# Layer-1 message loop on the Vector engine: one-hot masks and degree sums formed one chunk ahead, with the column index row held in PSUM

A Trainium2 kernel in raw Bass, reviewed for correctness before it was run.

## The reference

~~~python
import numpy as np
import jax
import jax.numpy as jnp
def _softmax(x, axis=-1):
    return jax.nn.softmax(x, axis=axis)
def _gelu(x):
    return jax.nn.gelu(x, approximate=True)
def _silu(x):
    return jax.nn.silu(x)
def _sigmoid(x):
    return jax.nn.sigmoid(x)
def _layernorm(x, axis=-1, eps=1e-05):
    m = jnp.mean(x, axis=axis, keepdims=True)
    v = jnp.var(x, axis=axis, keepdims=True)
    return (x - m) / jnp.sqrt(v + eps)
def _scatter_add(tgt, idx, src, axis=0):
    return tgt.at[idx].add(src)
def _segment_sum(src, seg, n):
    return jax.ops.segment_sum(src, seg, n)
kernel_name = 'mk_gnn_resnorm_d2_gnn_r8_be14cf'
def setup_inputs(seed: int=0):
    np.random.seed(seed)
    _w = jnp.asarray
    def _rec_inputs():
        import jax
        import jax.numpy as jnp
        _gk = jax.random.key(seed)
        x = -0.000202 + 1 * jax.random.normal(jax.random.fold_in(_gk, 1), (6250, 128), jnp.float32)
        src = jax.random.randint(jax.random.fold_in(_gk, 2), (100000,), 0, 6250, jnp.int32)
        dst = jax.random.randint(jax.random.fold_in(_gk, 3), (100000,), 0, 6250, jnp.int32)
        _o = jnp.argsort(dst, stable=True)
        src = src[_o]
        dst = dst[_o]
        edge_attr_16 = 0.000196303 + 1.00016 * jax.random.normal(jax.random.fold_in(_gk, 11), (100000, 16), jnp.float32)
        return (x, src, dst, edge_attr_16)
    x, src, dst, edge_attr_16 = _rec_inputs()
    def _L0_gnn_setup():
        import jax, jax.numpy as jnp
        import numpy as np
        N_NODES = 6250
        N_EDGES = 200000
        D = 128
        H = 8
        DH = D // H
        FF = 512
        EPS = 1e-05
        def _layer_norm(x, g, b):
            mu = jnp.mean(x, axis=-1, keepdims=True)
            var = jnp.mean(jnp.square(x - mu), axis=-1, keepdims=True)
            return (x - mu) * jax.lax.rsqrt(var + EPS) * g + b
        key = jax.random.key(seed)
        ks = jax.random.split(key, 12)
        s = 0.05
        X = jax.random.normal(ks[0], (N_NODES, D), dtype=jnp.float32)
        edge_index = jax.random.randint(ks[1], (2, N_EDGES), 0, N_NODES, dtype=jnp.int64)
        return {'X': X, 'edge_index': edge_index, 'Wq': jax.random.normal(ks[2], (D, D), dtype=jnp.float32) * s, 'Wk': jax.random.normal(ks[3], (D, D), dtype=jnp.float32) * s, 'Wv': jax.random.normal(ks[4], (D, D), dtype=jnp.float32) * s, 'W0': jax.random.normal(ks[5], (D, D), dtype=jnp.float32) * s, 'ln1_g': jnp.ones((D,), dtype=jnp.float32), 'ln1_b': jnp.zeros((D,), dtype=jnp.float32), 'fc1_w': jax.random.normal(ks[6], (D, FF), dtype=jnp.float32) * s, 'fc1_b': jnp.zeros((FF,), dtype=jnp.float32), 'fc2_w': jax.random.normal(ks[7], (FF, D), dtype=jnp.float32) * s, 'fc2_b': jnp.zeros((D,), dtype=jnp.float32), 'ln2_g': jnp.ones((D,), dtype=jnp.float32), 'ln2_b': jnp.zeros((D,), dtype=jnp.float32)}
    _L0_gnn_all = _L0_gnn_setup()
    _L0_gnn_in = {k: v for k, v in _L0_gnn_all.items() if k in ('Wq', 'Wk', 'Wv', 'W0', 'ln1_g', 'ln1_b', 'fc1_w', 'fc1_b', 'fc2_w', 'fc2_b', 'ln2_g', 'ln2_b')}
    del _L0_gnn_all
    def _L1_gnn_setup():
        import jax, jax.numpy as jnp
        import numpy as np
        N = 6250
        IN_DIM = 128
        OUT_DIM = 128
        EA_DIM = 16
        REQ_DIM = 16
        E_TOTAL = 200000
        def _directional_msg(x, src, dst, edge_attr, req, W1, b1, W2, b2, n_nodes):
            x_j = x[src]
            req_e = jnp.broadcast_to(req, (src.shape[0], req.shape[-1]))
            m = jnp.concatenate([x_j, edge_attr, req_e], axis=-1)
            h = jax.nn.relu(m @ W1 + b1) @ W2 + b2
            return jax.ops.segment_sum(h, dst, num_segments=n_nodes)
        key = jax.random.key(seed)
        ks = jax.random.split(key, 16)
        cat_dim = IN_DIM + EA_DIM + REQ_DIM
        s = 0.02
        return {'x': jax.random.normal(ks[0], (N, IN_DIM), dtype=jnp.float32), 'edge_index': jax.random.randint(ks[1], (2, E_TOTAL), 0, N, dtype=jnp.int32), 'edge_attr': jax.random.normal(ks[2], (E_TOTAL, EA_DIM), dtype=jnp.float32), 'req_emb': jax.random.normal(ks[3], (1, REQ_DIM), dtype=jnp.float32), 'W1f': jax.random.normal(ks[4], (cat_dim, OUT_DIM), dtype=jnp.float32) * s, 'b1f': jnp.zeros((OUT_DIM,), dtype=jnp.float32), 'W2f': jax.random.normal(ks[5], (OUT_DIM, OUT_DIM), dtype=jnp.float32) * s, 'b2f': jnp.zeros((OUT_DIM,), dtype=jnp.float32), 'W1b': jax.random.normal(ks[6], (cat_dim, OUT_DIM), dtype=jnp.float32) * s, 'b1b': jnp.zeros((OUT_DIM,), dtype=jnp.float32), 'W2b': jax.random.normal(ks[7], (OUT_DIM, OUT_DIM), dtype=jnp.float32) * s, 'b2b': jnp.zeros((OUT_DIM,), dtype=jnp.float32), 'Wu': jax.random.normal(ks[8], (OUT_DIM, OUT_DIM), dtype=jnp.float32) * s, 'bu': jnp.zeros((OUT_DIM,), dtype=jnp.float32), 'eps': jnp.zeros((1,), dtype=jnp.float32)}
    _L1_gnn_all = _L1_gnn_setup()
    _L1_gnn_in = {k: v for k, v in _L1_gnn_all.items() if k in ('req_emb', 'W1f', 'b1f', 'W2f', 'b2f', 'W1b', 'b1b', 'W2b', 'b2b', 'Wu', 'bu', 'eps')}
    del _L1_gnn_all
    return {'x': x, 'src': src, 'dst': dst, 'edge_attr_16': edge_attr_16, 'L0_gnn_Wq': _L0_gnn_in['Wq'], 'L0_gnn_Wk': _L0_gnn_in['Wk'], 'L0_gnn_Wv': _L0_gnn_in['Wv'], 'L0_gnn_W0': _L0_gnn_in['W0'], 'L0_gnn_ln1_g': _L0_gnn_in['ln1_g'], 'L0_gnn_ln1_b': _L0_gnn_in['ln1_b'], 'L0_gnn_fc1_w': _L0_gnn_in['fc1_w'], 'L0_gnn_fc1_b': _L0_gnn_in['fc1_b'], 'L0_gnn_fc2_w': _L0_gnn_in['fc2_w'], 'L0_gnn_fc2_b': _L0_gnn_in['fc2_b'], 'L0_gnn_ln2_g': _L0_gnn_in['ln2_g'], 'L0_gnn_ln2_b': _L0_gnn_in['ln2_b'], 'L1_gnn_req_emb': _L1_gnn_in['req_emb'], 'L1_gnn_W1f': _L1_gnn_in['W1f'], 'L1_gnn_b1f': _L1_gnn_in['b1f'], 'L1_gnn_W2f': _L1_gnn_in['W2f'], 'L1_gnn_b2f': _L1_gnn_in['b2f'], 'L1_gnn_W1b': _L1_gnn_in['W1b'], 'L1_gnn_b1b': _L1_gnn_in['b1b'], 'L1_gnn_W2b': _L1_gnn_in['W2b'], 'L1_gnn_b2b': _L1_gnn_in['b2b'], 'L1_gnn_Wu': _L1_gnn_in['Wu'], 'L1_gnn_bu': _L1_gnn_in['bu'], 'L1_gnn_eps': _L1_gnn_in['eps']}
def reference(x, src, dst, edge_attr_16, L0_gnn_Wq, L0_gnn_Wk, L0_gnn_Wv, L0_gnn_W0, L0_gnn_ln1_g, L0_gnn_ln1_b, L0_gnn_fc1_w, L0_gnn_fc1_b, L0_gnn_fc2_w, L0_gnn_fc2_b, L0_gnn_ln2_g, L0_gnn_ln2_b, L1_gnn_req_emb, L1_gnn_W1f, L1_gnn_b1f, L1_gnn_W2f, L1_gnn_b2f, L1_gnn_W1b, L1_gnn_b1b, L1_gnn_W2b, L1_gnn_b2b, L1_gnn_Wu, L1_gnn_bu, L1_gnn_eps):
    import jax
    import jax.numpy as jnp
    def _L0_gnn_ref(X, edge_index, Wq, Wk, Wv, W0, ln1_g, ln1_b, fc1_w, fc1_b, fc2_w, fc2_b, ln2_g, ln2_b):
        import jax, jax.numpy as jnp
        import numpy as np
        N_NODES = 6250
        N_EDGES = 200000
        D = 128
        H = 8
        DH = D // H
        FF = 512
        EPS = 1e-05
        def _layer_norm(x, g, b):
            mu = jnp.mean(x, axis=-1, keepdims=True)
            var = jnp.mean(jnp.square(x - mu), axis=-1, keepdims=True)
            return (x - mu) * jax.lax.rsqrt(var + EPS) * g + b
        N = X.shape[0]
        src = edge_index[0]
        dst = edge_index[1]
        q = (X @ Wq).reshape(N, H, DH)
        k = (X @ Wk).reshape(N, H, DH)
        v = (X @ Wv).reshape(N, H, DH)
        scores = jnp.einsum('ehd,ehd->eh', q[dst], k[src]) / jnp.sqrt(jnp.float32(DH))
        m = jax.ops.segment_max(scores, dst, num_segments=N)
        ex = jnp.exp(scores - m[dst])
        denom = jax.ops.segment_sum(ex, dst, num_segments=N)
        alpha = ex / (denom[dst] + 1e-09)
        agg = jax.ops.segment_sum(alpha[:, :, None] * v[src], dst, num_segments=N)
        embedding = agg.reshape(N, D) @ W0
        h1 = _layer_norm(X + embedding, ln1_g, ln1_b)
        ff = jax.nn.relu(h1 @ fc1_w + fc1_b) @ fc2_w + fc2_b
        return _layer_norm(h1 + ff, ln2_g, ln2_b)
    def _L1_gnn_ref(x, edge_index, edge_attr, req_emb, W1f, b1f, W2f, b2f, W1b, b1b, W2b, b2b, Wu, bu, eps):
        import jax, jax.numpy as jnp
        import numpy as np
        N = 6250
        IN_DIM = 128
        OUT_DIM = 128
        EA_DIM = 16
        REQ_DIM = 16
        E_TOTAL = 200000
        def _directional_msg(x, src, dst, edge_attr, req, W1, b1, W2, b2, n_nodes):
            x_j = x[src]
            req_e = jnp.broadcast_to(req, (src.shape[0], req.shape[-1]))
            m = jnp.concatenate([x_j, edge_attr, req_e], axis=-1)
            h = jax.nn.relu(m @ W1 + b1) @ W2 + b2
            return jax.ops.segment_sum(h, dst, num_segments=n_nodes)
        n_nodes = x.shape[0]
        E = edge_index.shape[1] // 2
        req = req_emb.reshape(1, -1)
        x_self = x
        src_f, dst_f = (edge_index[0, :E], edge_index[1, :E])
        src_b, dst_b = (edge_index[0, E:], edge_index[1, E:])
        h_in = _directional_msg(x, src_f, dst_f, edge_attr[:E], req, W1f, b1f, W2f, b2f, n_nodes)
        h_out = _directional_msg(x, src_b, dst_b, edge_attr[E:], req, W1b, b1b, W2b, b2b, n_nodes)
        h = (1.0 + eps) * x_self + h_in + h_out
        return jax.nn.relu(h @ Wu + bu)
    edge_index = jnp.stack([src, dst])
    x = _layernorm(x + _L0_gnn_ref(x, edge_index, L0_gnn_Wq, L0_gnn_Wk, L0_gnn_Wv, L0_gnn_W0, L0_gnn_ln1_g, L0_gnn_ln1_b, L0_gnn_fc1_w, L0_gnn_fc1_b, L0_gnn_fc2_w, L0_gnn_fc2_b, L0_gnn_ln2_g, L0_gnn_ln2_b), axis=-1)
    x = _layernorm(x + _L1_gnn_ref(x, edge_index, edge_attr_16, L1_gnn_req_emb, L1_gnn_W1f, L1_gnn_b1f, L1_gnn_W2f, L1_gnn_b2f, L1_gnn_W1b, L1_gnn_b1b, L1_gnn_W2b, L1_gnn_b2b, L1_gnn_Wu, L1_gnn_bu, L1_gnn_eps), axis=-1)
    return x
_drawn_inputs = setup_inputs
def setup_inputs(seed=0):
    import zlib
    import numpy as np
    out = dict(_drawn_inputs(seed))
    spreads = {'L0_gnn_ln1_g': (1.0, 0.2),
     'L0_gnn_ln1_b': (0.0, 0.1),
     'L0_gnn_fc1_b': (0.0, 0.1),
     'L0_gnn_fc2_b': (0.0, 0.1),
     'L0_gnn_ln2_g': (1.0, 0.2),
     'L0_gnn_ln2_b': (0.0, 0.1),
     'L1_gnn_b1f': (0.0, 0.286),
     'L1_gnn_b2f': (0.0, 0.1),
     'L1_gnn_b1b': (0.0, 0.434),
     'L1_gnn_b2b': (0.0, 0.1),
     'L1_gnn_bu': (0.0, 0.1)}
    factors = {'edge_attr_16': 7.416, 'L0_gnn_Wq': 4.043, 'L0_gnn_Wk': 4.015}
    for name, (base, spread) in spreads.items():
        noise = np.random.default_rng([zlib.crc32(name.encode()), seed]).standard_normal(out[name].shape)
        drawn = base * np.exp(spread * noise) if base else spread * noise
        out[name] = jnp.asarray(drawn.astype(out[name].dtype))
    for name, factor in factors.items():
        out[name] = (out[name] * factor).astype(out[name].dtype)
    return out
~~~

## The kernel before

This version passed the check below.

Parts that the change does not touch are left out, as marked.

~~~python
from contextlib import ExitStack
import concourse.bass as bass
from concourse import mybir
F32 = mybir.dt.float32
BF16 = mybir.dt.bfloat16
I32 = mybir.dt.int32
ALU = mybir.AluOpType
ACT = mybir.ActivationFunctionType
AX_X = mybir.AxisListType.X
ds = bass.ds
P = 128
N = 6250
D = 128
E = 100000
H = 8
DH = D // H
FF = 512
FC = FF // P
EA = 16
HALF = E // 2
EPS = 1e-5
BIG = 1e30
NT = 125
TILES = N // NT
GRP = 5
GROUPS = TILES // GRP
assert TILES * NT == N and GROUPS * GRP == TILES
AW = DH + 1
RW = H * AW
QKV = 3 * D
W = P
G = 14
CH = G * P
NW = N + W
PIECES = ((0, 4), (4, 3), (7, 4), (11, 3))
NP_ = len(PIECES)
PVA = 7
HW = H * G
RING = 4
TE = 112
NB0 = -(-E // CH)
ALL0 = (NB0 + 1) * CH
DB = CH + 2
DC = G + 2
ITERS0 = -(-(NB0 + N // W - RING) // RING)
assert RING * ITERS0 + RING + 4 <= TE <= P
BLK = -(-HALF // CH)
NB = 2 * BLK
# ... lines 49 to 54 left out
EG = 7
KE = EG * EA
KR = KE - EA
EN = EG * D
NE = G // EG
MAGIC = 1.5 * 2 ** 23
FAR = 1e5
BASE = 8
EP, EQ = 125, 400
def gnn_kernel(nc, x, src, dst, ea, wq, wk, wv, w0, ln1g, ln1b, fc1w, fc1b, fc2w, fc2b, ln2g, ln2b,
               req, w1f, b1f, w2f, b2f, w1b, b1b, w2b, b2b, wu, bu, eps, out):
    with ExitStack() as ctx:
        def dram(name, shape, dt):
            return nc.dram_tensor(name, shape, dt, kind="Internal").ap()
        def sb(name, shape, dt=F32):
            return ctx.enter_context(nc.sbuf_tensor(name, shape, dt))
        def sem(name):
            return ctx.enter_context(nc.semaphore(name))
# ... lines 73 to 84 left out
        xs = sb("xs", [P, TILES * D])
        nodes = sb("nodes", [P, NW])
        ident = sb("ident", [P, P])
        iota_row = sb("iota_row", [P, P])
        iota_col = sb("iota_col", [P, 1])
        ones = sb("ones", [P, P])
# ... lines 91 to 102 left out
        eps_ln = sb("eps_ln", [P, 1])
        tab_sb = [sb(f"tab_sb{l}", [1, 5 * TE], I32) for l in range(2)]
        iters_sb = sb("iters_sb", [1, 4], I32)
        nj = [sb(f"nj{l}", [P, TE]) for l in range(2)]
# ... lines 107 to 112 left out
        ARENA = 32864
# ... lines 114 to 146 left out
        av = carve(D)
        uc = carve(2)
        small = top[0]
        hot0 = RING * G * 2 * D + 2 * G * RW
        wqkv = carve(QKV, hot0)
        w1r = carve(2 * D)[0:EA]
        reql = carve(KE + 1)[0:EA]
        b1row = carve(2 * D)[0:1]
        reql_one = carve(KE + 1)[0:1]
        w2wu = carve(4 * D)
        assert top[0] <= hot0 + 2 * CH
        xT = carve(2 * GRP * P, 0)
        KVR = 3
        kvst = carve(KVR * GRP * QKV)
        srci = carve(2 * EQ).bitcast(I32)
        srcb = carve(EQ).bitcast(I32)
        dsti = carve(2 * EQ).bitcast(I32)
        dstf = carve(2 * EQ)
        FW = 2304
        assert FW >= ALL0 + DC - 1 - E and FW >= BASE1 - HALF
        fill = carve(FW)
        carve(0, small)
        iota_r = carve(64)
        first = carve(NB + 2)
        nch = carve(NB)
        cum = carve(NB)
        spos = carve(NB)
        hotv = carve(64)
        col = carve(8)
        tbe = carve(16)
        nTa = carve(GRP * NT, 0)
        nTh = carve(GRP * P)
        res = carve(GRP * D)
        h1 = carve(GRP * D)
        h1c = carve(2 * GRP * D)
        ffT = carve(FC * GRP * P)
        norm1 = [carve(n) for n in (GRP * 6, GRP * 2, GRP, GRP, GRP)]
        norm2 = [carve(n) for n in (GRP * 6, GRP * 2, GRP, GRP, GRP)]
        nTx = carve(GRP * P)
        res2 = carve(GRP * D)
        yst = carve(2 * GRP * 2 * D)
        middle = top[0]
        yg = carve(RING * G * D, 0)
        hot1 = carve(2 * G * W)
        hsum = carve(2 * W)
        hred = carve(7 * W)
        sel = carve(4)
        idx1 = carve(2 * G).bitcast(I32)
        dcol1 = carve(2 * G)
        dcr1 = carve(G)
        outT = carve(W)
        fout = carve(2 * D)
        norm3 = [carve(n) for n in (6, 2, 1, 1)]
        acc1 = carve(2 * NW, max(middle, top[0]))
        deg = carve(NW)
        ps = ctx.enter_context(nc.psum_tensor("ps", [P, 8 * 512], F32))
        def bank(b, n=1):
            return ps[:, b * 512:(b + n) * 512]
        s_const = sem("s_const"); s_pool = sem("s_pool")
        s_w = sem("s_w"); s_w2 = sem("s_w2"); s_w3 = sem("s_w3"); s_blk = sem("s_blk"); s_dst = sem("s_dst")
        s_x = [sem(f"s_x{k}") for k in range(GROUPS // 2)]
        s_xr = sem("s_xr")
        s_wmm = sem("s_wmm"); s_wcp = sem("s_wcp")
        s_xTp = sem("s_xTp"); s_xT = sem("s_xT"); s_kv = sem("s_kv")
        s_ca = sem("s_ca"); s_cv = sem("s_cv"); s_kvo = [sem(f"s_kvo{k}") for k in range(3)]
        s_pre = sem("s_pre"); s_d0 = sem("s_d0"); s_arr = sem("s_arr"); s_ea = sem("s_ea"); s_eac = sem("s_eac")
        s_first = [sem(f"s_first{l}") for l in range(2)]
        s_tab = sem("s_tab"); s_tabo = [sem(f"s_tabo{l}") for l in range(2)]
        s_tabi = [sem(f"s_tabi{l}") for l in range(2)]
        s_dv = sem("s_dv"); s_wq = sem("s_wq"); s_init = sem("s_init"); s_bank = sem("s_bank"); s_wu = sem("s_wu")
        s_njc = sem("s_njc")
        l_ix = [sem(f"l_ix{k}") for k in range(RING)]
        l_ld = [sem(f"l_ld{k}") for k in range(RING)]
        l_db = sem("l_db")
        l_qw = [sem(f"l_qw{k}") for k in range(2)]
        l_g = [[sem(f"l_g{u}_{k}") for k in range(NP_)] for u in range(RING)]
        l_hot = sem("l_hot"); l_sq = sem("l_sq"); l_hT = sem("l_hT"); l_q = sem("l_q"); l_prod = sem("l_prod")
        l_dif = sem("l_dif"); l_penl = sem("l_penl"); l_dcr = sem("l_dcr"); l_paq = sem("l_paq"); l_paqc = sem("l_paqc")
        l_ml = sem("l_ml"); l_lr = sem("l_lr"); l_xy = sem("l_xy"); l_cd = sem("l_cd"); l_d = sem("l_d"); l_e = sem("l_e")
        l_pva = sem("l_pva"); l_pvb = sem("l_pvb"); l_agg = sem("l_agg"); l_cur = sem("l_cur"); l_av = sem("l_av")
        l_ra = sem("l_ra"); l_avT = sem("l_avT"); l_over = sem("l_over")
        n_aT = sem("n_aT"); n_emb = sem("n_emb")
        n_v = [sem(f"n_v{k}") for k in range(3)]
        n_s = [sem(f"n_s{k}") for k in range(3)]
        n_r = [sem(f"n_r{k}") for k in range(2)]
        n_n1 = sem("n_n1")
        n_h1 = sem("n_h1"); n_hTp = sem("n_hTp")
        n_hT = sem("n_hT"); n_f1 = sem("n_f1"); n_f1s = sem("n_f1s"); n_f2 = sem("n_f2")
        n_h1c = sem("n_h1c"); n_x1 = sem("n_x1"); n_x1c = sem("n_x1c"); n_xTp = sem("n_xTp"); n_xT = sem("n_xT")
        n_y = sem("n_y"); n_ys = sem("n_ys"); n_yo = sem("n_yo"); n_yfree = sem("n_yfree")
        m_pool = sem("m_pool"); m_buf = sem("m_buf")
# ... lines 238 to 240 left out
        m_g = l_g
        m_dcr = sem("m_dcr"); m_sel = sem("m_sel"); m_hot = sem("m_hot"); m_eTp = sem("m_eTp"); m_eT = sem("m_eT"); m_u = sem("m_u")
        m_hid = sem("m_hid"); m_con = sem("m_con"); m_agg = sem("m_agg"); m_acc = sem("m_acc")
        f_o = sem("f_o"); f_r = sem("f_r"); f_x = sem("f_x"); f_tp = sem("f_tp"); f_var = sem("f_var"); f_sd = sem("f_sd")
        f_out = sem("f_out"); f_dma = sem("f_dma")
        block = ctx.enter_context(nc.Block())
        dst_halves = dst.rearrange("(h p c) -> p h c", h=2, c=EQ)
        src_halves = src.rearrange("(h p c) -> p h c", h=2, c=EQ)
        v3 = lambda a, b: a.rearrange("p (b c) -> p b c", b=b)
        acts = lambda j: j // 2 + 1
        vecs = lambda j: (j + 1) // 2
        by_tile = lambda i: nodes[:, 0:N].rearrange("f (p t) -> f t p", t=TILES)[:, ds(i * GRP, GRP), :]
        def bases(eng, *pairs):
            for s_, lag in pairs:
# ... lines 255 to 285 left out
        def _(sp):
# ... lines 287 to 290 left out
            for k in range(GROUPS // 2):
                sp.dma_start(v3(xs[:, :], TILES)[0:NT, k * span:(k + 1) * span, :], x_rows[:, k * span:(k + 1) * span, :]).then_inc(s_x[k], 16)
                if k == 0:
                    sp.dma_start(v3(xs[:, :], TILES)[NT:P, :, :], x_rows[0:P - NT, :, :]).then_inc(s_xr, 16)
            one = lambda a: a.rearrange("(a n) -> a n", a=1)
            sp.wait_ge(s_pool, 3)
            sp.dma_start(one(d0[0:1]), fill[0:1, 0:1]).then_inc(s_d0, 16)
# ... lines 298 to 300 left out
            sp.wait_ge(s_d0, 48)
            marks = lambda a: a[0:NB * CH].rearrange("(b c) -> b c", c=CH)[:, 0:1]
            sp.dma_start(firsts[0].rearrange("(b c) -> b c", c=1), marks(d0[1:1 + NB * CH]), allow_slow_non_contiguous=True).then_inc(s_first[0], 16)
            gap, tail = BASE1 - HALF, ALL1 - END1
# ... lines 305 to 308 left out
            sp.wait_ge(s_first[0], 16)
            spread = lambda l: sp.dma_start(first[:, 0:NB], firsts[l].rearrange("(a b) -> a b", a=1).to_broadcast([P, NB])).then_inc(s_first[l], 16)
            spread(0)
            sp.dma_start(one(i0[E:ALL0]), fill[2:3, 0:ALL0 - E].bitcast(I32)).then_inc(s_arr, 16)
# ... lines 313 to 329 left out
            def load_table(l):
                sp.wait_ge(s_tabo[l], 32 + 16 * l)
                sp.dma_start(tab_sb[l][:, :], tabs[l].rearrange("(a e) f -> a (e f)", a=1)).then_inc(s_tabi[l], 16)
                sp.dma_start(nj[l][:, :], negs[l].rearrange("(a e) -> a e", a=1).to_broadcast([P, TE])).then_inc(s_tabi[l], 16)
                if l:
                    sp.dma_start(way_sb[:, :], ways.rearrange("(a e) f -> a (e f)", a=1).to_broadcast([P, 2 * TE])).then_inc(s_tabi[l], 16)
            by_row = lambda t, a, n: t[0:N, :].rearrange("(p t) d -> p t d", t=TILES)[:, a:a + n, :]
            kvst_s = kvst.rearrange("p (u t d) -> p u t d", u=KVR, t=GRP)
            def store_rows(i):
# ... lines 339 to 359 left out
            sp.wait_ge(s_d0, 48)
            n0 = sp.value_load(iters_sb[0:1, 0:1], min_val=1, max_val=ITERS0)
            bases(sp, (l_dcr, 0), (l_hT, 0))
            ended = counter(sp, "ended", BASE + 1)
            picked = counter(sp, "picked", BASE - 1)
            formed = counter(sp, "formed", BASE + 3)
            asked = counter(sp, "asked", BASE + 2 * NP_)
            all_i = counter(sp, "all_i", 16)
# ... lines 368 to 370 left out
            all_l = counter(sp, "all_l", 48)
            entry0 = lambda chunk, f, top_: sp.value_load(tab_sb[0][0:1, ds(5 * chunk + f, 1)], min_val=0, max_val=top_)
            by_lane = lambda a: a.rearrange("(p g) -> p g", g=G)
            def load_index(chunk, r):
                off = entry0(chunk, 0, NB * CH)
# ... lines 376 to 380 left out
            def load_line(chunk):
                off = entry0(chunk, 0, NB * CH)
                sp.dma_start(dstb, d0[ds(off, DB)].rearrange("(a n) -> a n", a=1).to_broadcast([P, DB])).then_inc(l_db, 16)
            def load_queries(chunk, u):
                base = entry0(chunk, 1, N)
                sp.dma_start(v3(qwin, 2)[:, u, :], q_tab[ds(base, W), :]).then_inc(l_qw[u], 16)
            def sp_edges(r, new, a_, b_, c_, e_):
                if new is None:
                    return
                u = r % 2
                if b_ is not None:
                    sp.wait_ge(s_d0, 48)
                    sp.wait_ge(l_dcr, picked)
# ... lines 394 to 397 left out
                sp.wait_ge(s_d0, 48)
                sp.wait_ge(l_hT, formed)
                load_line(new + 3)
                sp.wait_ge(s_arr, 16 * 3)
                sp.wait_ge(l_q, asked)
                load_queries(new + 3, 1 - u)
                for c in (ended, picked, formed):
                    sp.reg_add(c, c, 1)
                sp.reg_add(asked, asked, NP_)
# ... lines 407 to 449 left out
            sp.wait_ge(m_buf, 4)
            n1 = sp.value_load(iters_sb[0:1, 1:2], min_val=1, max_val=ITERS1)
            spent = counter(sp, "spent", BASE + NP_)
            copied = counter(sp, "copied", BASE + 1)
# ... lines 454 to 458 left out
            def offset(chunk):
                return sp.value_load(tab_sb[1][0:1, ds(5 * chunk, 1)], min_val=0, max_val=NB * CH)
            def load_attr(chunk, u):
                off = offset(chunk)
# ... lines 463 to 467 left out
            def next_attr(chunk, u):
# ... lines 469 to 471 left out
                sp.reg_add(copied, copied, 1)
            def sp_msgs(r, new, a_, b_, c_):
                u = r % 2
                if new is not None:
                    next_attr(new + 3, 1 - u)
                    sp.wait_ge(s_eac, 32)
                    sp.wait_ge(m_hid, spent)
                    sp.wait_ge(m_dcr, prepared)
                    load_edges(new + 2, u)
                    sp.reg_add(spent, spent, NP_)
                    sp.reg_add(prepared, prepared, 1)
                if c_ is not None:
                    base = sp.value_load(tab_sb[1][0:1, ds(5 * c_ + 1, 1)], min_val=0, max_val=N - W)
                    sp.wait_ge(f_out, made)
                    sp.wait_ge(f_dma, stored)
                    sp.dma_start(out[ds(base, W), :], v3(fout, 2)[:, 1 - u, :]).then_inc(f_dma, 16)
                    sp.reg_add(made, made, 1)
                    sp.reg_add(stored, stored, 16)
# ... lines 490 to 498 left out
        def _(pool):
# ... lines 500 to 502 left out
            pool.wait_ge(s_const, 2)
            g.affine_select(out=ident[:, :], in_=ident[:, :], compare_op=ALU.not_equal, fill=1.0, base=0,
                            pattern=[[-1, P]], channel_multiplier=1).then_inc(s_const, 1)
            g.iota(iota_row[:, :], [[1, P]], base=0, channel_multiplier=0, allow_small_or_imprecise_dtypes=True).then_inc(s_const, 1)
            g.iota(iota_col[:, :], [[0, 1]], base=0, channel_multiplier=1, allow_small_or_imprecise_dtypes=True).then_inc(s_const, 1)
            g.memset(fill, 0.0).then_inc(s_pool, 1)
            pool.wait_ge(s_pool, 1)
            g.affine_select(out=fill, in_=fill, compare_op=ALU.not_equal, fill=FAR, base=-1,
                            pattern=[[0, FW]], channel_multiplier=1).then_inc(s_pool, 1)
            pool.wait_ge(s_pool, 2)
            g.memset(fill[0:1, :], -1.0).then_inc(s_pool, 1)
            g.iota(iota_r, [[RING, 64]], base=0, channel_multiplier=0, allow_small_or_imprecise_dtypes=True).then_inc(s_pool, 1)
            g.memset(eat[:, :], 0.0)
            g.memset(eaT[:, :], 1.0)
# ... lines 517 to 551 left out
            def pool_pass(new, mid, old):
                if new is not None:
                    pool.wait_ge(n_h1, new + 1)
                    g.tensor_tensor(v3(h1c[:, ds((new % 2) * (GRP * D), GRP * D)], GRP), v3(h1, GRP),
                                    rows[:, 2:3, :].to_broadcast([P, GRP, D]), ALU.add).then_inc(n_h1c, 1)
                if old is not None:
                    pool.wait_ge(n_xT, old + 1)
# ... lines 559 to 592 left out
        def _(act):
# ... lines 594 to 601 left out
            for k, t in enumerate((ln1g, ln1b, fc2b, ln2g, ln2b)):
                act.dma_start(rows[:, k, :], row(t).to_broadcast([P, D])).then_inc(s_w2, 16)
            for k, (w, b) in enumerate(((w1f, b1f), (w1b, b1b))):
                act.dma_start(w1x[:, k * D:(k + 1) * D], w[0:D, :]).then_inc(s_w2, 16)
# ... lines 606 to 609 left out
            act.dma_start(bucol[:, :], bu.rearrange("(p a) -> p a", a=1)).then_inc(s_w2, 16)
            act.dma_start(epsc[:, :], row(eps).to_broadcast([P, 1])).then_inc(s_w2, 16)
            act.wait_ge(s_blk, 3)
            for k, w in enumerate((w1f, w1b)):
# ... lines 614 to 672 left out
            def penalties(u, r):
# ... lines 674 to 676 left out
                a.activation(v3(penl, RING)[:, r, 0:HW].rearrange("p (h g) -> p h g", h=H)[:, :, 1:G],
                             steps[:, None, 1:G].to_broadcast([P, H, G - 1]), ACT.Copy, scale=-BIG).then_inc(l_penl, 1)
                act.reg_add(plus1, plus1, 1)
            def act_edges(r, new, a_, b_, c_, e_):
                u = r % 2
                if b_ is not None:
                    a.activation(v3(dcr, 2)[:, u, :], v3(dcol, RING)[:, (r + 2) % RING, 1:G + 1], ACT.Identity,
                                 bias=nj[0][:, ds(b_, 1)]).then_inc(l_dcr, 1)
                if c_ is not None:
                    a.activation(uc[:, 1 - u:2 - u], ucol[:, ds(c_, 1)], ACT.Copy)
                    act.wait_ge(l_agg, minus3)
                    a.activation(v3(cur, 2)[:, 1 - u, :], bank(5)[:, 0:RW], ACT.Copy).then_inc(l_cur, 1)
                if e_ is not None:
                    base = act.value_load(tab_sb[0][0:1, ds(5 * e_ + 1, 1)], min_val=0, max_val=N)
                    act.wait_ge(l_ra, minus4)
                    a.activation(nodes[:, ds(base, W)], bank(7)[:, 0:W], ACT.Copy).then_inc(l_avT, 1)
                if b_ is not None:
                    act.wait_ge(l_d, minus2)
# ... lines 695 to 767 left out
            def act_rows(chunk, u, before):
                act.wait_ge(m_ld[u], landed_)
                act.wait_ge(m_hot, before)
                a.activation(dcr1, v3(dcol1, 2)[:, u, :], ACT.Identity, bias=nj[1][:, ds(chunk, 1)]).then_inc(m_dcr, 1)
                a.activation(v3(sel, 2)[:, u, :], way_sb[:, ds(chunk * 2, 2)], ACT.Copy).then_inc(m_sel, 1)
            def act_attr(u, made_):
                act.wait_ge(m_eTp, made_)
                a.activation(v3(eaT, 2)[0:KE, u, :], bank(4)[0:KE, 0:NE * P], ACT.Copy).then_inc(m_eT, 1)
            def act_relu(u, k):
# ... lines 777 to 779 left out
                act.reg_add(mixed_, mixed_, 1)
            def act_msgs(r, new, a_, b_, c_):
                u = r % 2
                if new is not None:
# ... lines 784 to 792 left out
                if b_ is not None:
                    act.wait_ge(f_o, prev)
                    if c_ is not None:
                        act.wait_ge(f_tp, older)
                    a.activation(outT, bank(4)[:, NE * P:NE * P + W], ACT.Relu, bias=bucol[:, :]).then_inc(f_r, 1)
                if c_ is not None:
                    act.wait_ge(f_var, older)
                    a.activation(norm3[2], norm3[1][:, 1:2], ACT.Sqrt, bias=eps_ln[:, :]).then_inc(f_sd, 1)
                for c in (now, prev, older, third):
# ... lines 802 to 812 left out
        def _(pe):
# ... lines 814 to 867 left out
            def queries(u, k, again):
# ... lines 869 to 879 left out
                if k == NP_ - 1:
                    pe.reg_add(plus1, plus1, 1)
                    if u:
                        pe.reg_add(window, window, 16)
            def pe_edges(r, new, a_, b_, c_, e_):
                u = r % 2
                w = 1 - u
# ... lines 887 to 990 left out
            yg_s = yg.rearrange("p (u g d) -> p u g d", u=RING, g=G)
            hot1_s = hot1.rearrange("p (u g n) -> p u g n", u=2, g=G)
            def attr_T(u):
                pe.wait_ge(m_at[u], landed_)
# ... lines 995 to 997 left out
            def attr(u, j, way):
                s0, n = PIECES[j]
                k, a0 = divmod(s0, EG)
                mm(bank(j)[:, 0:n * D], eaT_s[:, u, k * P:(k + 1) * P], w1blk[:, ds(way + a0 * D, n * D)]).then_inc(m_u, 1)
            def pe_msgs(r, new, a_, b_, c_):
                u = r % 2
                w = 1 - u
                if new is not None:
                    way = pe.value_load(tab_sb[1][0:1, ds(5 * (new + 1) + 3, 1)], min_val=0, max_val=EN)
                    pe.wait_ge(m_hot, now)
                    pe.wait_ge(m_sel, now)
                    mm(bank(6 + u)[0:2, W:2 * W], v3(sel, 2)[:, u, :], v3(hsum, 2)[:, u, :])
                    for k, (s0, n) in enumerate(PIECES):
                        pe.wait_ge(m_con, piece_)
                        for t in range(s0, s0 + n):
                            last = mm(bank(6 + u)[:, 0:W], yg_s[:, r, t, :], hot1_s[:, u, t, :], start=(t == 0), stop=(t == G - 1))
                        if k == NP_ - 1:
                            last.then_inc(m_agg, 1)
# ... lines 1016 to 1019 left out
                if a_ is not None:
                    base = pe.value_load(tab_sb[1][0:1, ds(5 * a_ + 1, 1)], min_val=0, max_val=N - W)
                    pe.wait_ge(m_acc, last_)
                    if new is not None:
                        pe.wait_ge(m_eT, third)
                    to = bank(4)[:, NE * P:NE * P + W]
                    mm(to, w2u[:, 0:D], acc1[:, ds(base, W)], start=True, stop=False)
                    mm(to, w2u[:, D:2 * D], acc1[:, ds(base + NW, W)], start=False, stop=False)
                    mm(to, w2u[:, 2 * D:3 * D], nodes[:, ds(base, W)], start=False, stop=False)
                    mm(to, dbu[:, :], deg[0:2, ds(base, W)], start=False, stop=True).then_inc(f_o, 1)
                if b_ is not None:
                    pe.wait_ge(f_x, prev)
                    if c_ is not None:
                        pe.wait_ge(f_out, older)
                    tp(bank(5)[:, 0:D], outT, ident[:, :]).then_inc(f_tp, 1)
                if new is not None:
                    if u:
                        pe.reg_add(landed_, landed_, 16)
                    pe.wait_ge(m_eT, third)
                    attr_T(w)
                for c in (last_, now, prev, older, ahead, third):
                    pe.reg_add(c, c, 1)
            attr_T(0)
            way = pe.value_load(tab_sb[1][0:1, 3:4], min_val=0, max_val=EN)
            pe.wait_ge(m_eT, now)
            for j in range(NP_):
                attr(0, j, way)
# ... lines 1047 to 1052 left out
        def _(dve):
# ... lines 1054 to 1068 left out
            def chunk_table(l):
# ... lines 1070 to 1086 left out
                k = iota_col[0:rows_, :]
                c = lambda n: col[0:rows_, n:n + 1]
                which, below, off, tile, way = (c(n) for n in range(5))
                link(ts(hotv[0:rows_, 0:nv], cum[0:rows_, 0:nv], k, 0.0, ALU.is_le, ALU.add, accum_out=which))
                link(ts(hotv[0:rows_, 0:nv], iota_row[0:rows_, 0:nv], which, None, ALU.is_equal))
                link(tt(hotv[0:rows_, 0:nv], hotv[0:rows_, 0:nv], spos[0:rows_, 0:nv], ALU.mult))
                link(v.tensor_reduce(off, hotv[0:rows_, 0:nv], AX_X, ALU.add))
                link(ts(tile, k, step, None, ALU.mult))
                link(tt(off, off, tile, ALU.add))
# ... lines 1096 to 1140 left out
            dve.wait_ge(s_init, 3)
            n0 = dve.value_load(iters_sb[0:1, 0:1], min_val=1, max_val=ITERS0)
            now = counter(dve, "dve_now", BASE + 1)
            minus1 = counter(dve, "dve_minus1", BASE)
            minus2 = counter(dve, "dve_minus2", BASE - 1)
# ... lines 1146 to 1157 left out
            scan, stt = v.tensor_tensor_scan, v.scalar_tensor_tensor
            byh = lambda t: t.rearrange("p (h g) -> p h g", h=H)
            def steps(u, r):
                dve.wait_ge(s_init, 3)
# ... lines 1162 to 1174 left out
            def scores(r, k):
# ... lines 1176 to 1181 left out
                done = v.tensor_reduce(sco_s[:, r, :].rearrange("p (h g) -> p g h", h=H)[:, s0:s0 + n, :],
                                       keys.rearrange("p g (h w) -> p g h w", h=H), AX_X, ALU.add)
                if k == NP_ - 1:
                    link(done)
                dve.reg_add(piece_, piece_, 1)
            def local_max(r):
                fl, pl = mx[0], penl_s[:, r, :]
                dve.wait_ge(l_penl, now)
                link(scan(fl, pl[:, 0:HW], sco_s[:, r, :], -BIG, op0=ALU.add, op1=ALU.max))
                scan(ml_s[:, r, ::-1], pl[:, HW:0:-1], fl[:, ::-1], -BIG, op0=ALU.add, op1=ALU.max).then_inc(l_ml, 1)
# ... lines 1192 to 1209 left out
            def averages(u, r, c_):
                sums = cur_s[:, u, :].rearrange("p (h w) -> p h w", h=H)
                dve.wait_ge(l_cur, minus3)
                if not (type(c_) is int and c_ == 0):
                    dve.wait_ge(l_ra, minus4)
                    dve.wait_ge(l_avT, minus4)
                    link(stt(ctmp[0:1, :].rearrange("p (h w) -> p h w", h=H), bank(7)[0:1, W:W + RW].rearrange("p (h w) -> p h w", h=H),
                             hot_s[0:1, u, 0, 0:1], fac_s[0:1, r, :, None].to_broadcast([1, H, AW]), ALU.mult, ALU.mult))
                    link(tt(cur_s[0:1, u, :], cur_s[0:1, u, :], ctmp[0:1, :], ALU.add))
                link(ts(rden, sums[:, :, DH], 1e-9, None, ALU.add))
                link(v.reciprocal(rden, rden))
                tt(av.rearrange("p (h w) -> p h w", h=H), sums[:, :, 0:DH], rden[:, :, None].to_broadcast([P, H, DH]), ALU.mult).then_inc(l_av, 1)
            def masks(u):
                dve.wait_ge(l_dcr, minus2)
                tt(hot_s[:, u, :, :], iota_row[:, None, :].to_broadcast([P, G, P]), dcr_s[:, u, :, None].to_broadcast([P, G, P]),
                   ALU.is_equal).then_inc(l_hot, 1)
            def weighted(u, r):
                dve.wait_ge(l_e, minus2)
                for s0, s1, done in ((0, PVA, l_pva), (PVA, G, l_pvb)):
                    tt(contrib_s[:, u, s0:s1, :, 0:DH], kv_s[:, r, s0:s1, D:2 * D].rearrange("p g (h w) -> p g h w", h=H),
                       contrib_s[:, u, s0:s1, :, DH:AW].to_broadcast([P, s1 - s0, H, DH]), ALU.mult).then_inc(done, 1)
            def dve_edges(r, new, a_, b_, c_, e_):
                u = r % 2
                if new is not None:
                    scores(r, 0)
                if b_ is not None:
                    differences((r + 2) % RING)
                if new is not None:
# ... lines 1238 to 1242 left out
                if new is not None:
                    steps(1 - u, (r + 1) % RING)
                    lanes((r + 2) % RING)
                if b_ is not None:
                    masks(u)
                    weighted(u, (r + 2) % RING)
                if new is not None:
# ... lines 1250 to 1252 left out
                    if r == RING - 1:
                        dve.reg_add(landed4, landed4, 16 * 4)
                        dve.reg_add(landed3, landed3, 16 * 3)
                for c in (now, minus1, minus2, minus3, minus4):
                    dve.reg_add(c, c, 1)
            steps(0, 0)
# ... lines 1259 to 1278 left out
            r3, q3, h3 = v3(res, GRP), v3(res2, GRP), v3(h1, GRP)
            rowb = lambda k: rows[:, k:k + 1, :].to_broadcast([P, GRP, D])
            def dve_pass(new, mid, old):
                xg = lambda at: v3(xs[:, ds(at * (GRP * D), GRP * D)], GRP)
                if old is not None:
                    dve.wait_ge(n_f2, old + 1)
                    dve.wait_ge(n_h1c, old + 1)
                    dve.wait_ge(n_xTp, old + 1)
                    hc3 = v3(h1c[:, ds((old % 2) * (GRP * D), GRP * D)], GRP)
                    link(tt(q3, hc3, v3(bank(2, 2)[:, 0:GRP * D], GRP), ALU.add))
                    statistics(q3, n_v[1], norm2)
                    dve.wait_ge(n_s[1], old + 1)
                    link(normalise(q3, q3, norm2))
                    link(tt(q3, q3, rowb(3), ALU.mult))
                    link(tt(q3, q3, rowb(4), ALU.add))
                    link(tt(q3, q3, xg(old), ALU.add))
                    statistics(q3, n_v[2], norm2)
                if new is not None:
                    dve.wait_ge(n_emb, new + 1)
                    link(tt(r3, xg(new), v3(bank(0, 2)[:, 0:GRP * D], GRP), ALU.add))
                    statistics(r3, n_v[0], norm1)
                if old is not None:
                    dve.wait_ge(n_s[2], old + 1)
                    scales(norm2, n_r[1])
                if new is not None:
                    dve.wait_ge(n_s[0], new + 1)
                    scales(norm1, n_r[0])
                    dve.wait_ge(n_n1, new + 1)
                    link(tt(r3, r3, rowb(0), ALU.mult))
                    if mid is not None:
                        dve.wait_ge(n_hTp, mid + 1)
                        dve.wait_ge(n_h1c, mid + 1)
                    tt(h3, r3, rowb(1), ALU.add).then_inc(n_h1, 1)
            dve.wait_ge(s_xr, 16)
            passes3(dve, dve_pass)
            dve.wait_ge(n_y, GROUPS)
            dve.wait_ge(n_x1c, GROUPS + 1)
            dve.wait_ge(m_pool, 2)
            v.memset(mark[:, 0:1], 0.0).then_inc(m_buf, 2)
            dve.wait_ge(m_buf, 4)
            dve.wait_ge(s_tabi[1], 48)
            n1 = dve.value_load(iters_sb[0:1, 1:2], min_val=1, max_val=ITERS1)
            bases(dve, (m_hot, 0), (m_hid, 0), (m_acc, 0), (f_x, 0), (f_var, 0), (f_out, 0))
            last_ = counter(dve, "dve_last", BASE)
            dve.reg_mov(now, BASE + 1)
            prev = counter(dve, "dve_prev", BASE - 1)
            older = counter(dve, "dve_older", BASE - 2)
            block_ = counter(dve, "dve_block", BASE + 1)
            stored = counter(dve, "dve_stored", 16)
            yg_s = yg.rearrange("p (u g d) -> p u g d", u=RING, g=G)
            hot1_s = hot1.rearrange("p (u g n) -> p u g n", u=2, g=G)
            half = lambda n: hred[:, 0:n * W]
            def dve_hot(u):
                dve.wait_ge(m_dcr, now)
                link(tt(hot1_s[:, u, :, :], iota_row[:, None, :].to_broadcast([P, G, W]), dcr1[:, :, None].to_broadcast([P, G, W]),
                        ALU.is_equal))
                rows_of = lambda t, n: hot1[:, (u * G + t) * W:(u * G + t + n) * W]
                link(tt(half(7), rows_of(0, 7), rows_of(7, 7), ALU.add))
                link(tt(half(3), half(3), hred[:, 3 * W:6 * W], ALU.add))
                link(tt(half(1), half(1), hred[:, W:2 * W], ALU.add))
                link(tt(half(1), half(1), hred[:, 2 * W:3 * W], ALU.add))
                tt(v3(hsum, 2)[:, u, :], half(1), hred[:, 6 * W:7 * W], ALU.add).then_inc(m_hot, 1)
            def hidden_rows(u, j):
                s0, n = PIECES[j]
                dve.wait_ge(m_g[u][j], landed4 if n == 4 else landed3)
                dve.wait_ge(m_u, block_)
                rows_ = yg_s[:, u, s0:s0 + n, :]
                tt(rows_, v3(bank(j)[:, 0:n * D], n), rows_, ALU.add).then_inc(m_hid, 1)
                dve.reg_add(block_, block_, 1)
            def dve_msgs(r, new, a_, b_, c_):
                u = r % 2
                w = 1 - u
                if new is not None:
                    dve_hot(u)
                    for j in range(NP_):
                        hidden_rows(r, j)
                    if r == RING - 1:
                        dve.reg_add(landed4, landed4, 16 * 4)
                        dve.reg_add(landed3, landed3, 16 * 3)
                if c_ is not None:
                    dve.wait_ge(f_tp, older)
                    link(v.bn_stats(norm3[0], bank(5)[:, 0:D]), apart=True)
                    v.bn_aggr(norm3[1], norm3[0]).then_inc(f_var, 1)
                if b_ is not None:
                    base = dve.value_load(tab_sb[1][0:1, ds(5 * b_ + 1, 1)], min_val=0, max_val=N - W)
                    dve.wait_ge(f_r, prev)
                    tt(outT, outT, nodes[:, ds(base, W)], ALU.add).then_inc(f_x, 1)
                if a_ is not None:
                    into = dve.value_load(tab_sb[1][0:1, ds(5 * a_ + 2, 1)], min_val=0, max_val=2 * NW - W)
                    at = dve.value_load(tab_sb[1][0:1, ds(5 * a_ + 4, 1)], min_val=0, max_val=N)
                    dve.wait_ge(m_agg, last_)
                    sums, degs = acc1[:, ds(into, W)], deg[0:2, ds(at, W)]
                    tt(sums, sums, bank(6 + w)[:, 0:W], ALU.add)
                    tt(degs, degs, bank(6 + w)[0:2, W:2 * W], ALU.add).then_inc(m_acc, 1)
                if c_ is not None:
                    dve.wait_ge(f_sd, older)
                    dve.wait_ge(f_dma, stored)
                    link(v.reciprocal(norm3[3], norm3[2]))
                    ts(v3(fout, 2)[:, w, :], bank(5)[:, 0:D], norm3[1][:, 0:1], norm3[3], ALU.subtract, ALU.mult).then_inc(f_out, 1)
                    dve.reg_add(stored, stored, 16)
                for c in (last_, now, prev, older):
                    dve.reg_add(c, c, 1)
            passes4(dve, dve_msgs, n1)
_INS = ['x', 'src', 'dst', 'edge_attr_16', 'L0_gnn_Wq', 'L0_gnn_Wk', 'L0_gnn_Wv', 'L0_gnn_W0', 'L0_gnn_ln1_g',
        'L0_gnn_ln1_b', 'L0_gnn_fc1_w', 'L0_gnn_fc1_b', 'L0_gnn_fc2_w', 'L0_gnn_fc2_b', 'L0_gnn_ln2_g', 'L0_gnn_ln2_b',
        'L1_gnn_req_emb', 'L1_gnn_W1f', 'L1_gnn_b1f', 'L1_gnn_W2f', 'L1_gnn_b2f', 'L1_gnn_W1b', 'L1_gnn_b1b',
        'L1_gnn_W2b', 'L1_gnn_b2b', 'L1_gnn_Wu', 'L1_gnn_bu', 'L1_gnn_eps']
_OUTS = [((6250, 128), 'float32')]
def kernel(**inputs):
    import numpy as _np
    import concourse.bacc as _bacc
    from concourse import mybir as _mybir
    from concourse.bass_utils import run_bass_kernel_spmd as _run
    nc = _bacc.Bacc("TRN2", target_bir_lowering=False, num_devices=1)
    arrays, args = {}, []
    for name in _INS:
        a = _np.ascontiguousarray(inputs[name])
        arrays[f"in_{name}_dram"] = a
        args.append(nc.dram_tensor(f"in_{name}_dram", a.shape, _mybir.dt.from_np(a.dtype), kind="ExternalInput").ap())
    for i, (shape, dtype) in enumerate(_OUTS):
        dt = _mybir.dt.from_np(_np.dtype(dtype))
        args.append(nc.dram_tensor(f"out_{i}_dram", shape, dt, kind="ExternalOutput").ap())
    gnn_kernel(nc, *args)
    r = _run(nc, [arrays], core_ids=[0])
    got = tuple(r.results[0][f"out_{i}_dram"] for i in range(len(_OUTS)))
    return got[0]
~~~

## The change

The change takes the one-hot mask and its degree sum off the head of each message trip. The mask for the next chunk is now formed after the current chunk's hidden rows and the previous chunk's accumulation, so the TensorEngine finds it ready. The five-step addition tree and its scratch `hred` give way to one `tensor_reduce` over a rearranged view. The column indices are copied once into the free part of PSUM bank 5, so the compare reads one PSUM and one SBUF operand.

~~~diff
--- before.py
+++ after.py
@@ -188,9 +188,8 @@
         middle = top[0]
         yg = carve(RING * G * D, 0)
         hot1 = carve(2 * G * W)
         hsum = carve(2 * W)
-        hred = carve(7 * W)
         sel = carve(4)
         idx1 = carve(2 * G).bitcast(I32)
         dcol1 = carve(2 * G)
         dcr1 = carve(G)
@@ -1320,25 +1319,22 @@
             n1 = dve.value_load(iters_sb[0:1, 1:2], min_val=1, max_val=ITERS1)
             bases(dve, (m_hot, 0), (m_hid, 0), (m_acc, 0), (f_x, 0), (f_var, 0), (f_out, 0))
             last_ = counter(dve, "dve_last", BASE)
             dve.reg_mov(now, BASE + 1)
+            next_ = counter(dve, "dve_next", BASE + 2)
             prev = counter(dve, "dve_prev", BASE - 1)
             older = counter(dve, "dve_older", BASE - 2)
             block_ = counter(dve, "dve_block", BASE + 1)
             stored = counter(dve, "dve_stored", 16)
             yg_s = yg.rearrange("p (u g d) -> p u g d", u=RING, g=G)
             hot1_s = hot1.rearrange("p (u g n) -> p u g n", u=2, g=G)
-            half = lambda n: hred[:, 0:n * W]
-            def dve_hot(u):
-                dve.wait_ge(m_dcr, now)
-                link(tt(hot1_s[:, u, :, :], iota_row[:, None, :].to_broadcast([P, G, W]), dcr1[:, :, None].to_broadcast([P, G, W]),
+            columns1 = bank(5)[:, D:D + W]
+            v.tensor_copy(columns1, iota_row[:, :])
+            def dve_hot(u, formed):
+                dve.wait_ge(m_dcr, formed)
+                link(tt(hot1_s[:, u, :, :], columns1[:, None, :].to_broadcast([P, G, W]), dcr1[:, :, None].to_broadcast([P, G, W]),
                         ALU.is_equal))
-                rows_of = lambda t, n: hot1[:, (u * G + t) * W:(u * G + t + n) * W]
-                link(tt(half(7), rows_of(0, 7), rows_of(7, 7), ALU.add))
-                link(tt(half(3), half(3), hred[:, 3 * W:6 * W], ALU.add))
-                link(tt(half(1), half(1), hred[:, W:2 * W], ALU.add))
-                link(tt(half(1), half(1), hred[:, 2 * W:3 * W], ALU.add))
-                tt(v3(hsum, 2)[:, u, :], half(1), hred[:, 6 * W:7 * W], ALU.add).then_inc(m_hot, 1)
+                v.tensor_reduce(v3(hsum, 2)[:, u, :], hot1_s[:, u, :, :].rearrange("p g n -> p n g"), AX_X, ALU.add).then_inc(m_hot, 1)
             def hidden_rows(u, j):
                 s0, n = PIECES[j]
                 dve.wait_ge(m_g[u][j], landed4 if n == 4 else landed3)
                 dve.wait_ge(m_u, block_)
@@ -1348,9 +1344,8 @@
             def dve_msgs(r, new, a_, b_, c_):
                 u = r % 2
                 w = 1 - u
                 if new is not None:
-                    dve_hot(u)
                     for j in range(NP_):
                         hidden_rows(r, j)
                     if r == RING - 1:
                         dve.reg_add(landed4, landed4, 16 * 4)
@@ -1358,27 +1353,30 @@
                 if c_ is not None:
                     dve.wait_ge(f_tp, older)
                     link(v.bn_stats(norm3[0], bank(5)[:, 0:D]), apart=True)
                     v.bn_aggr(norm3[1], norm3[0]).then_inc(f_var, 1)
-                if b_ is not None:
-                    base = dve.value_load(tab_sb[1][0:1, ds(5 * b_ + 1, 1)], min_val=0, max_val=N - W)
-                    dve.wait_ge(f_r, prev)
-                    tt(outT, outT, nodes[:, ds(base, W)], ALU.add).then_inc(f_x, 1)
                 if a_ is not None:
                     into = dve.value_load(tab_sb[1][0:1, ds(5 * a_ + 2, 1)], min_val=0, max_val=2 * NW - W)
                     at = dve.value_load(tab_sb[1][0:1, ds(5 * a_ + 4, 1)], min_val=0, max_val=N)
                     dve.wait_ge(m_agg, last_)
                     sums, degs = acc1[:, ds(into, W)], deg[0:2, ds(at, W)]
                     tt(sums, sums, bank(6 + w)[:, 0:W], ALU.add)
                     tt(degs, degs, bank(6 + w)[0:2, W:2 * W], ALU.add).then_inc(m_acc, 1)
+                if new is not None:
+                    dve_hot(w, next_)
+                if b_ is not None:
+                    base = dve.value_load(tab_sb[1][0:1, ds(5 * b_ + 1, 1)], min_val=0, max_val=N - W)
+                    dve.wait_ge(f_r, prev)
+                    tt(outT, outT, nodes[:, ds(base, W)], ALU.add).then_inc(f_x, 1)
                 if c_ is not None:
                     dve.wait_ge(f_sd, older)
                     dve.wait_ge(f_dma, stored)
                     link(v.reciprocal(norm3[3], norm3[2]))
                     ts(v3(fout, 2)[:, w, :], bank(5)[:, 0:D], norm3[1][:, 0:1], norm3[3], ALU.subtract, ALU.mult).then_inc(f_out, 1)
                     dve.reg_add(stored, stored, 16)
-                for c in (last_, now, prev, older):
+                for c in (last_, now, next_, prev, older):
                     dve.reg_add(c, c, 1)
+            dve_hot(0, now)
             passes4(dve, dve_msgs, n1)
 _INS = ['x', 'src', 'dst', 'edge_attr_16', 'L0_gnn_Wq', 'L0_gnn_Wk', 'L0_gnn_Wv', 'L0_gnn_W0', 'L0_gnn_ln1_g',
         'L0_gnn_ln1_b', 'L0_gnn_fc1_w', 'L0_gnn_fc1_b', 'L0_gnn_fc2_w', 'L0_gnn_fc2_b', 'L0_gnn_ln2_g', 'L0_gnn_ln2_b',
         'L1_gnn_req_emb', 'L1_gnn_W1f', 'L1_gnn_b1f', 'L1_gnn_W2f', 'L1_gnn_b2f', 'L1_gnn_W1b', 'L1_gnn_b1b',
~~~

## The check

The check is the build for the chip, then a run in the instruction-level simulator with its race detector on. The run must end, and the outputs must be finite and agree with the reference within bounds. The ways it can end:

A. it passes
B. a data race: two accesses to the same memory (SBUF, PSUM or DRAM) that nothing orders, a PSUM bank conflict among them
C. a semaphore race: a wait that different increments can meet, or an increment or clear that is not ordered with a wait and can change what the wait sees
D. deadlock or hang: instructions wait on each other for ever, whether the build finds the cycle, the simulator stops, or the run times out
E. NaN or inf turns up in an output or on the way
F. wrong values: finite, but they differ from the reference by more than the check allows
G. a read of memory that was never written or still holds another tile's data, or an access out of bounds
H. the build refuses the kernel: no space, an operand or instruction that the hardware rules do not allow, or a check of the builder such as low-precision accumulation
I. the chip stops the program with an error

## The review, before the run

**Mask double buffer.** In trip T, `dve_hot(w, next_)` writes `hot1[w]` and `hsum[w]` for chunk T+1. Chunk T-1 used that slot last. The call follows `dve.wait_ge(m_agg, last_)`, which the last matmul of chunk T-1 raises. In trip 0 slot 1 is unused. Safe.

**`m_hot` and `m_dcr` counts.** `dve_hot(0, now)` waits for BASE+1 and raises `m_hot` to BASE+1, which PE's first wait needs. Trip 0 then waits for BASE+2. `act_rows(chunk, u, before)` takes its chunk and threshold as parameters, and `dcr1` is single. That fits a prologue call plus `new + 1` in the loop, so the extra mask after the last chunk finds its increment. The ACT loop body is hidden, which leaves a small deadlock risk. `dcr1` reuse stays covered by the wait on `m_hot`.

**Banks 6 and 7.** PE's write for chunk T must follow DVE's read for chunk T-2. That read, in `a_` of trip T-1, now precedes the mask that raises `m_hot`. PE also waits `m_acc`. Safe.

**Bank 5 inside the loop.** PE transposes into `bank(5)[:, 0:D]`, while DVE reads `columns1` from the same bank.
- PE waits `f_x`, and DVE raises `f_x` after the mask of that trip. This holds because `b_` was moved below `dve_hot`.
- PE also waits `f_out` before it overwrites the rows that `ts` reads.
- The next trip's mask follows `dve.wait_ge(f_tp, older)`.
- The first transpose, where `c_` is None, is still behind `f_x`.

There is no conflict on bank 5 in the loop. Node-phase users of bank 5 should be finished by `n_y` and `m_buf`. The transpose leaves the data in columns D to D+W alone.

**Arena.** Without `hred`, `sel` starts at word 11008, still above `middle` (10335). `acc1` starts at 11476 instead of 12372, so the zeroed span newly covers only words 11476 to 12371. These lie in the last layer-0 key/value ring slot, which the span already partly covered. No overlap with node-phase buffers.

**Accumulator across trips.** `tt(sums, sums, ...)` has no link, and windows of successive chunks may overlap. The link inside `dve_hot` now follows it in the same trip, so the next trip's read is still ordered.

**Shapes and numerics.** The view `p g n -> p n g` reduced over X gives [P, W]. Sums of at most fourteen zeros and ones are exact. Only one tensor input comes from PSUM.

**Least trusted: setting up `columns1`.** The line is `v.tensor_copy(columns1, iota_row[:, :])`. It has no `link` and no increment. The next DVE datapath instruction is the compare in `dve_hot(0, now)`, which reads all of `columns1`.

Only `dve.wait_ge(m_dcr, formed)` stands between them. ACT raises `m_dcr` after `m_ld` and an `m_hot` threshold. The `m_hot` base is set by `bases(dve, ...)` before the copy, so nothing in that chain follows the copy.

Program order on one engine does not close this. The Trainium skill page "VectorE: DVE Perf Modes" says the drain between Vector instructions does not make a same-engine read-after-write safe and that a semaphore is needed. Elsewhere the visible DVE code links such pairs: `link(v.reciprocal(norm3[3], norm3[2]))` before `ts`, and `link(tt(hot1_s...))` before the reduction. A race detector that holds the kernel to this rule should report a PSUM write and read with no order between them. The values in the simulator would probably be right. The remedy is `link(v.tensor_copy(...))`.

The main doubt is whether the detector counts two neighbouring instructions of one engine as ordered. The consistent use of `link` on a hot path suggests it does not.

Chances: A 26, B 60, C 2, D 5, E 1, F 2, G 1, H 2, I 1.

Forecast: B

## The result

The version failed with a data race.

~~~text
RaceCondition: Single-core race (core 0)
READ(ps) without proper synchronization with prior op WRITE(ps) which is DVE instruction #2254, but this READ is only synchronized with DVE instructions through #2253.
Prior Instruction I-6877 : DVE TensorCopy out=[dt.float32@ps_set+2688:[[4096, 128], [1, 128]]] in=[dt.float32@iota_row_set:[[128, 128], [1, 128]]] 
Current Instruction I-6879 : DVE TensorTensor wait:S[m_dcr]>=R[DVE_dve_now] out=[dt.float32@arena_set+7168:[[32864, 128], [1, 1792]]] in=[dt.float32@ps_set+2688:[[4096, 128], [0, 14], [1, 128]], dt.float32@arena_set+11068:[[32864, 128], [1, 14], [0, 128]]] op=AluOpType.is_equal  update:S[s_dv]++1
~~~

## The repair

A later version passed the same check. Against the failing version:

~~~diff
--- before.py
+++ after.py
@@ -1322,19 +1322,19 @@
             dve.reg_mov(now, BASE + 1)
             next_ = counter(dve, "dve_next", BASE + 2)
             prev = counter(dve, "dve_prev", BASE - 1)
             older = counter(dve, "dve_older", BASE - 2)
             block_ = counter(dve, "dve_block", BASE + 1)
             stored = counter(dve, "dve_stored", 16)
             yg_s = yg.rearrange("p (u g d) -> p u g d", u=RING, g=G)
             hot1_s = hot1.rearrange("p (u g n) -> p u g n", u=2, g=G)
             columns1 = bank(5)[:, D:D + W]
-            v.tensor_copy(columns1, iota_row[:, :])
+            link(v.tensor_copy(columns1, iota_row[:, :]))
             def dve_hot(u, formed):
                 dve.wait_ge(m_dcr, formed)
                 link(tt(hot1_s[:, u, :, :], columns1[:, None, :].to_broadcast([P, G, W]), dcr1[:, :, None].to_broadcast([P, G, W]),
                         ALU.is_equal))
                 v.tensor_reduce(v3(hsum, 2)[:, u, :], hot1_s[:, u, :, :].rearrange("p g n -> p n g"), AX_X, ALU.add).then_inc(m_hot, 1)
             def hidden_rows(u, j):
                 s0, n = PIECES[j]
                 dve.wait_ge(m_g[u][j], landed4 if n == 4 else landed3)
                 dve.wait_ge(m_u, block_)
@@ -1348,30 +1348,31 @@
                     for j in range(NP_):
                         hidden_rows(r, j)
                     if r == RING - 1:
                         dve.reg_add(landed4, landed4, 16 * 4)
                         dve.reg_add(landed3, landed3, 16 * 3)
                 if c_ is not None:
                     dve.wait_ge(f_tp, older)
                     link(v.bn_stats(norm3[0], bank(5)[:, 0:D]), apart=True)
                     v.bn_aggr(norm3[1], norm3[0]).then_inc(f_var, 1)
+                if b_ is not None:
+                    dve.wait_ge(f_r, prev)
                 if a_ is not None:
                     into = dve.value_load(tab_sb[1][0:1, ds(5 * a_ + 2, 1)], min_val=0, max_val=2 * NW - W)
                     at = dve.value_load(tab_sb[1][0:1, ds(5 * a_ + 4, 1)], min_val=0, max_val=N)
                     dve.wait_ge(m_agg, last_)
                     sums, degs = acc1[:, ds(into, W)], deg[0:2, ds(at, W)]
                     tt(sums, sums, bank(6 + w)[:, 0:W], ALU.add)
                     tt(degs, degs, bank(6 + w)[0:2, W:2 * W], ALU.add).then_inc(m_acc, 1)
                 if new is not None:
                     dve_hot(w, next_)
                 if b_ is not None:
                     base = dve.value_load(tab_sb[1][0:1, ds(5 * b_ + 1, 1)], min_val=0, max_val=N - W)
-                    dve.wait_ge(f_r, prev)
                     tt(outT, outT, nodes[:, ds(base, W)], ALU.add).then_inc(f_x, 1)
                 if c_ is not None:
                     dve.wait_ge(f_sd, older)
                     dve.wait_ge(f_dma, stored)
                     link(v.reciprocal(norm3[3], norm3[2]))
                     ts(v3(fout, 2)[:, w, :], bank(5)[:, 0:D], norm3[1][:, 0:1], norm3[3], ALU.subtract, ALU.mult).then_inc(f_out, 1)
                     dve.reg_add(stored, stored, 16)
                 for c in (last_, now, next_, prev, older):
                     dve.reg_add(c, c, 1)
~~~

## Which parts matter

Each of these was run through the same check:

- only the part of the repair at lines 1331 to 1331 (from `v.tensor_copy(columns1, iota_row[:, :])`) of the failing version: failed with a data race ("RaceCondition: Single-core race (core 0) / WRITE(arena) without proper synchronization with prior op READ(arena) which is PE instruction #2560, but this WRITE is only synchronized with PE instructions through #2559. / Prior Instruction I-4770 :  PE Matmult out=[dt.float32@ps_set+2304:[[4096, 128], [1, 128]]] in=[dt.float32@arena_set:R[PE_tmp_4768][[32864, 128], [1, 128]], dt.float32@w2u_set:[[384, 128], [1, 128]]] start_tensor_calc=True stop_tensor_calc=False tile_size=(128, 128) tile_position=(0, 0) ")
- only the part of the repair at lines 1357 to 1357 (from `if a_ is not None:`) of the failing version: failed with a data race, as before
- only the part of the repair at lines 1368 to 1368 (from `dve.wait_ge(f_r, prev)`) of the failing version: failed with a data race, as before
- the repair without its part at lines 1331 to 1331 (from `v.tensor_copy(columns1, iota_row[:, :])`) of the failing version: failed with a data race, as before
- the repair without its part at lines 1357 to 1357 (from `if a_ is not None:`) of the failing version: failed with a data race ("RaceCondition: Single-core race (core 0) / WRITE(arena) without proper synchronization with prior op READ(arena) which is PE instruction #2560, but this WRITE is only synchronized with PE instructions through #2559. / Prior Instruction I-4770 :  PE Matmult out=[dt.float32@ps_set+2304:[[4096, 128], [1, 128]]] in=[dt.float32@arena_set:R[PE_tmp_4768][[32864, 128], [1, 128]], dt.float32@w2u_set:[[384, 128], [1, 128]]] start_tensor_calc=True stop_tensor_calc=False tile_size=(128, 128) tile_position=(0, 0) ")
- the repair without its part at lines 1368 to 1368 (from `dve.wait_ge(f_r, prev)`) of the failing version: passed the check

## Why

The failing version holds at least two separate data races. The tool reports the first, and the runs of parts bring out the second.

**First race: the copied column row.** `v.tensor_copy(columns1, iota_row[:, :])` writes the column index row into bank 5 without `link` and without an increment. The next compare, in `dve_hot(0, now)`, reads that row.

The message matches this. `ps_set+2688` is 5·512 + 128, the address of `bank(5)[:, D:D + W]`. The reading instruction writes `arena_set+7168`, which is RING·G·D = 4·14·128, the start of `hot1`. It waits on `S[m_dcr]>=R[DVE_dve_now]`, so it is the call before `passes4`.

That wait concerns ACT's `dcr1` and does not cover the copy. The copy is DVE #2254, and the read is ordered only through #2253. `link(...)` around the copy closes the gap. With that part alone the check fails on a different race, and without it the check fails as before.

**Second race: the accumulator windows.** Two operations meet on `acc1`:
- PE in trip T takes `a_` as chunk T-1 and reads `acc1`, at `ds(base, W)` and `ds(base + NW, W)`, in the first two of the four matmuls that end in `.then_inc(f_o, 1)`.
- DVE in trip T+1 takes `a_` as chunk T and writes `tt(sums, sums, bank(6 + w)[:, 0:W], ALU.add)`, whose window can overlap the one PE is reading.

DVE's own wait there is `dve.wait_ge(m_agg, last_)`, for chunk T. PE raises that on the aggregation's last matmul, which stands before those four matmuls in the same PE trip. So `m_agg` does not cover the reads.

The old code was protected by the order of blocks. The `b_` block, with `dve.wait_ge(f_r, prev)`, stood before the `a_` block. In DVE's trip T+1, `prev` names chunk T-1. ACT raises `f_r` only after `act.wait_ge(f_o, prev)`, and PE raises `f_o` on the last of the four matmuls. The change moved `b_` below `a_` and took the wait with it.

The second message fits. The PE instruction writes `ps_set+2304` = 4·512 + 256, which is bank 4 at `NE * P`. Its other operand is `w2u_set` at offset 0, and `start_tensor_calc=True`, so it is the first of the four matmuls. The printed text does not name the writing instruction. The accumulate into `sums` is the write in the reordered blocks that fits.

**The repair.** Two parts are needed, and each without the other fails:
- Line 1331, `link` on the copy, orders the copy before the compare.
- Line 1357, `if b_ is not None: dve.wait_ge(f_r, prev)` ahead of the `a_` block, restores the order between PE's reads and the accumulate.

Both put in a real order rather than hide the access from the checker. Deleting the wait at line 1368 is tidying: the repair without it passes, since the earlier wait already reached the same value.

Removing `hred`, the single `tensor_reduce`, the `next_` counter and the mask formed a chunk ahead all stay in the passing version. They are not faults.

The evidence does not settle whether either race would have changed any output value in the simulator, nor how far successive windows actually overlap in this data.

## On a chip

Possibly both would do harm. The skill page "VectorE: DVE Perf Modes" reports stale reads on trn2 for a Vector read right behind a Vector write with no semaphore, so the first mask could be built from stale columns; the page does not show a case with the data in PSUM. For the accumulator, the skill page "Trainium Architecture — The Big Picture" calls unsynchronised access by two engines to one memory a real hazard, but whether rows read too late would be corrected by a later store is not shown.

## The review in hindsight

The forecast was right, and the deciding step was to ask what stood between the copy and the compare: "Only `dve.wait_ge(m_dcr, formed)` stands between them." The remedy named, `link(v.tensor_copy(...))`, is the first part of the repair.

The review still missed the second race, and its remedy alone fails the check. Under "Accumulator across trips" it says "The link inside `dve_hot` now follows it in the same trip, so the next trip's read is still ordered." That asks only about DVE against DVE. PE also reads `acc1`, in `mm(to, w2u[:, 0:D], acc1[:, ds(base, W)], start=True, stop=False)`.

The review noticed the moved block and counted it a gain: "This holds because `b_` was moved below `dve_hot`." It did not ask what `dve.wait_ge(f_r, prev)` had guarded in its old place. The chain `f_o` to `f_r`, and the place of `.then_inc(m_agg, 1)` before the `a_` matmuls, were printed in the PE and ACT code.

## What to carry to other kernels

When a block is moved down past another, list every wait that moves with it and ask which later accesses it was ordering, including accesses that have nothing to do with that block's own operands. For each buffer that is accumulated in place, check the next write against the reads by every other engine, and check whether the semaphore waited on is raised before or after those reads in the reader's program order. A set-up write placed just before a same-engine read needs a wait on it or an explicit drain ahead of that read, because program order does not give that order. Once one race is found, keep looking: here fixing the first only brought out the second.
